# A change to a kernel

A Trainium2 kernel in raw Bass. Each change is traced through the code before it is run; then its result is given, and at the end why.

## The inputs

From the reference program:

~~~python
kernel_name = 'mk_seq_postln_d1_jaxref_r4_c9e7ab'
_drawn_inputs = setup_inputs
def setup_inputs(seed: int=0):
    np.random.seed(seed)
    _w = jnp.asarray
    def _L0_attn_setup():
        import jax, jax.numpy as jnp
        import numpy as np
        B, T, D_MODEL, D_STATE = (8, 512, 256, 64)
        key = jax.random.key(seed)
        ks = jax.random.split(key, 11)
        def lecun(k, shape):
            fan_in = shape[0]
            return jax.random.normal(k, shape, jnp.float32) / jnp.sqrt(jnp.float32(fan_in))
        return {'x': jax.random.normal(ks[0], (B, T, D_MODEL), jnp.float32), 'W_in': lecun(ks[1], (D_MODEL, D_STATE)), 'b_in': jnp.zeros((D_STATE,), jnp.float32), 'W_gate': lecun(ks[2], (D_MODEL, D_MODEL)), 'b_gate': jnp.zeros((D_MODEL,), jnp.float32), 'A': lecun(ks[3], (D_STATE, D_STATE)), 'Bm': lecun(ks[4], (D_STATE, D_STATE)), 'C': lecun(ks[5], (D_MODEL, D_STATE)), 'D': lecun(ks[6], (D_MODEL, D_STATE)), 'W_out': lecun(ks[7], (D_MODEL, D_MODEL)), 'b_out': jnp.zeros((D_MODEL,), jnp.float32)}
    _L0_attn_in = _L0_attn_setup()
    def _L0_ffn_setup():
        import jax, jax.numpy as jnp
        import numpy as np
        def _binarize(w):
            alpha = jax.lax.stop_gradient(jnp.mean(jnp.abs(w), axis=1, keepdims=True))
            bw = alpha * jnp.sign(w)
            return w + jax.lax.stop_gradient(bw - w)
        key = jax.random.key(seed)
        k1, k2, k3, k4, k5 = jax.random.split(key, 5)
        D, H = (256, 1024)
        x = jax.random.normal(k1, (64, 196, D), dtype=jnp.float32)
        w1 = jax.random.normal(k2, (H, D), dtype=jnp.float32) * 0.02
        b1 = jax.random.normal(k3, (H,), dtype=jnp.float32) * 0.02
        w2 = jax.random.normal(k4, (D, H), dtype=jnp.float32) * 0.02
        b2 = jax.random.normal(k5, (D,), dtype=jnp.float32) * 0.02
        return {'x': x, 'w1': w1, 'b1': b1, 'w2': w2, 'b2': b2}
    _L0_ffn_in = _L0_ffn_setup()
    _d = {'L0_attn_x': _L0_attn_in['x'], 'L0_attn_W_in': _L0_attn_in['W_in'], 'L0_attn_b_in': _L0_attn_in['b_in'], 'L0_attn_W_gate': _L0_attn_in['W_gate'], 'L0_attn_b_gate': _L0_attn_in['b_gate'], 'L0_attn_A': _L0_attn_in['A'], 'L0_attn_Bm': _L0_attn_in['Bm'], 'L0_attn_C': _L0_attn_in['C'], 'L0_attn_D': _L0_attn_in['D'], 'L0_attn_W_out': _L0_attn_in['W_out'], 'L0_attn_b_out': _L0_attn_in['b_out'], 'L0_ffn_w1': _L0_ffn_in['w1'], 'L0_ffn_b1': _L0_ffn_in['b1'], 'L0_ffn_w2': _L0_ffn_in['w2'], 'L0_ffn_b2': _L0_ffn_in['b2']}
    _x0 = _d['L0_attn_x']
    _d['L0_attn_x'] = jax.random.normal(jax.random.fold_in(jax.random.key(seed), 1), (2, 4096, 256), dtype=_x0.dtype)
    del _x0
    return _d
def setup_inputs(seed=0):
    import zlib
    import numpy as np
    out = dict(_drawn_inputs(seed))
    spreads = {'L0_attn_b_in': (0.0, 0.52), 'L0_attn_b_gate': (0.0, 0.727), 'L0_attn_b_out': (0.0, 0.1)}
    factors = {'L0_ffn_b1': 8.0, 'L0_ffn_b2': 2.923}
    for name, (base, spread) in spreads.items():
        noise = np.random.default_rng([zlib.crc32(name.encode()), seed]).standard_normal(out[name].shape)
        drawn = base * np.exp(spread * noise) if base else spread * noise
        out[name] = jnp.asarray(drawn.astype(out[name].dtype))
    for name, factor in factors.items():
        out[name] = (out[name] * factor).astype(out[name].dtype)
    return out
~~~

## The kernel

This version passes the check below. Parts that the changes do not touch are left out, as marked.

~~~python
from contextlib import ExitStack
import concourse.bass as bass
from concourse import mybir
F32 = mybir.dt.float32
F16 = mybir.dt.float16
F32R = mybir.dt.float32r
I32 = mybir.dt.int32
ALU = mybir.AluOpType
ACT = mybir.ActivationFunctionType
AX = mybir.AxisListType
P = 128
STEPS = 4
RING = 3
WARM = 40
LN_EPS = 1e-5
GUESS_TOLERANCE = 2.0 ** -18
X_SCALE = 1024.0
TOP = 2.0 ** 14
EXPONENT_BITS = 0x7F800000
def gated_rnn_ffn(nc, x, W_in, b_in, W_gate, b_gate, A, Bm, C, D, W_out, b_out, w1, b1, w2, b2, out):
    BATCH, T, DM = x.shape
    NS = A.shape[0]
    H = w1.shape[0]
    KD = DM // P
    HC = H // P
    CHUNKS = P // BATCH
    L = T // CHUNKS
    NB = L // STEPS
    N = STEPS * P
    T0 = L - WARM
    B0 = T0 // STEPS
    PREP = 9
    WHOLE_U = 3
    BEFORE = 5
    IN_PARTS = NB - 2
    GATE_ORDER = (9, 12, 15, 2, 5, 0, 1, 6, 7, 8, 3, 4, 10, 11, 13, 14)
    FIRST_Y = (WARM + 10 * STEPS + 3, WARM + 11 * STEPS + 1)
    FIRST_OUT = WARM + L - 7
# ... lines 39 to 41 left out
    def turned_at(t):
        return divmod(t + 2 * STEPS + 1, STEPS)
    def pieces_at(t):
        if t < WHOLE_U * STEPS or t in FIRST_Y or FIRST_OUT <= t < FIRST_OUT + STEPS:
            return 0
        return 1 if t < NB * STEPS - 7 else 2 if t < NB * STEPS - STEPS else 3
    def pieces_before(t):
        return sum(pieces_at(i) for i in range(t))
    def gate_half_done(g):
        return next((t for t in range(WARM + L) if pieces_before(t + 1) >= 6 * g + 6), WARM + L)
    x_rows = x.rearrange("b (c s) d -> (b c) s d", s=L)
    out_rows = out.rearrange("b (c s) d -> (b c) s d", s=L)
    with ExitStack() as ctx:
        def sb(name, shape, dt=F32):
            return ctx.enter_context(nc.sbuf_tensor(name, shape, dt))
        def sem(name):
            return ctx.enter_context(nc.semaphore(name))
        xT = sb("xT", [P, NB, KD, N])
        with nc.sbuf_tensor("gT_parts", [P, NB, KD, N], F32R) as gT_parts:
# ... lines 61 to 63 left out
        with nc.sbuf_tensor("w_in", [P, KD, P], F32) as w_in:
# ... lines 65 to 70 left out
        with nc.sbuf_tensor("w_pack", [P, KD, P], F32R) as w_pack:
            pass
        cd_hi = sb("cd_hi", [P, DM], F32R)
        w1s = sb("w1s", [P, HC, KD, P], F16)
# ... lines 75 to 77 left out
        b1_col = sb("b1_col", [P, HC])
        alpha1 = sb("alpha1", [P, HC])
# ... lines 80 to 89 left out
        with nc.sbuf_tensor("xg_hi", [P, 2, KD, N], F32R) as xg_hi, nc.sbuf_tensor("xg_lo", [P, 2, KD, N], F32R) as xg_lo:
# ... lines 91 to 97 left out
        with nc.sbuf_tensor("w_gate_hi", [P, KD, DM], F32R) as w_gate_hi, \
                nc.sbuf_tensor("w_gate_lo", [P, KD, DM], F32R) as w_gate_lo:
            pass
        hid = sb("hid", [P, 3, 2, N], F16)
# ... lines 102 to 106 left out
        bank = [ctx.enter_context(nc.psum_tensor(f"bank{i}", [P, N], F32)) for i in range(8)]
# ... lines 108 to 158 left out
        s_t = sem("gated_y_ready")
# ... lines 160 to 182 left out
        s_f1 = sem("hidden_product")
        s_gelu = sem("gelu_ready")
        s_hhi = sem("hidden_hi_ready")
        s_hlo = sem("hidden_lo_ready")
        s_f2 = sem("ffn_product")
# ... lines 188 to 204 left out
        def xrow_buf(slot):
            return gT[:, 6 + slot].rearrange("p k n -> p (k n)").rearrange("p (s d) -> p s d", d=DM)
        def parts_of(o):
            place, other = divmod(o - WHOLE_U, RING)
            if other:
                return xg_hi[:, 1], xg_lo[:, 1]
            return (gT_parts[:, 0], gT_parts[:, 1]) if place % 2 else (xg_hi[:, 0], xg_lo[:, 0])
        u_rest = hid[:, 2, 0, :].bitcast(F32)
        def pair_of(which):
            return bank[which][:, :].rearrange("p (e d) -> p e d", d=DM)
        def rows_of(buf, n):
            return buf[:, n].rearrange("p k n -> p (k n)").rearrange("p (s d) -> p s d", d=DM)
        x1T = xT[:, :, :, :].rearrange("p b k n -> p b (k n)").bitcast(F16).rearrange(
            "p b (q h s k r) -> p b q h s k r", q=2, h=2, s=2, k=KD)
        x1_parts = gT[:, :, :, :].rearrange("p b k n -> p b (k n)").bitcast(F16).rearrange(
# ... lines 220 to 229 left out
        gap = x1_rows[0:NS, 0, 0:P - BATCH].rearrange("p (b c) -> p b c", b=BATCH)
        ones = x1_rows[:, 2, 0:P]
        gap_max = small[0:NS, 0:1]
        gap_flag = small[0:NS, 1:2]
        bound = small[:, 2:2 + HC]
        bound_max = small[:, 10:11]
        bound_all = small[0:1, 11:12]
        inv_scale = small[:, 12:13]
        hid_scale = small[:, 13:14]
        bound_pow = small[:, 14:15]
        abs_b1 = small[:, 16:16 + HC]
        HALVES = (slice(0, NS), slice(NS, P))
        PAIRS = ((0, 1), (2, 3))
        HIDDEN_BANKS = (3, 4, 5)
        TURNED = 2
        def beside(n, half):
            return hu[HALVES[half], bass.ds(n * STEPS + (1 - half), STEPS), :]
        def y_bank(n, m):
            return bank[2 + m if n < 2 else 2]
        def out_bank(n, pair):
            return bank[(4 if n == 0 else 6) + pair]
        def due(b):
            return 0 <= b < NB
        block = ctx.enter_context(nc.Block())
        @block.sync
        def _(sp):
            for s in range(STEPS):
                sp.dma_start(xrow_buf(0)[:, s, :], x_rows[:, T0 + s, :]).then_inc(s_x0[s], 16)
            for o in range(1, RING):
                sp.dma_start(xrow_buf(o), x_rows[:, T0 + o * STEPS:T0 + (o + 1) * STEPS, :]).then_inc(s_xin[o], 16)
            for o in range(RING, NB):
                block_o = (B0 + o) % NB
                sp.wait_ge(s_xt, (o - RING + 1) * STEPS)
                sp.dma_start(xrow_buf(o % RING), x_rows[:, block_o * STEPS:(block_o + 1) * STEPS, :]
                             ).then_inc(s_xin[o % RING], 16)
                if o == RING + 1:
                    sp.dma_start(w1_stage, w1.rearrange("(j p) d -> p j d", p=P)).then_inc(s_w12, 16)
                if o == RING + 2:
                    sp.dma_start(w2_stage, w2.rearrange("(k p) h -> p k h", p=P)).then_inc(s_w12, 16)
            for i, (turned, rows) in enumerate((
                    (w1s[:, :, :, :].rearrange("p j k h -> p (j k) h"), w1_sgn.rearrange("p j d -> p (j d)")),
                    (w2s[:, :, :, :].rearrange("p k j d -> p (k j) d"), w2_sgn.rearrange("p k h -> p (k h)")))):
                sp.wait_ge(s_sgn, i + 1)
                sp.dma_start(turned, rows, transpose=True).then_inc(s_wt, 16)
            sp.wait_ge(s_gmm, (IN_PARTS - 1) * KD)
            sp.dma_start(x_load[:, :, :], x_rows[:, 0:STEPS, :]).then_inc(s_xl, 16)
            def load_x(b):
                sp.wait_ge(s_sum1, b * 2)
                sp.dma_start(x_load[:, :, :], x_rows[:, b * STEPS:(b + 1) * STEPS, :]).then_inc(s_xl, 16)
            def turn(b, pair):
                sp.wait_ge(s_xlo, b * 2 + pair + 1)
                sp.dma_start(x1T[:, b, pair].rearrange("p h s k r -> p (h s k) r"),
                             x1_parts[:, b, pair].rearrange("p h c -> p (h c)"), transpose=True).then_inc(s_xtd, 16)
            def store(b):
                sp.wait_ge(s_or, b + 1)
                sp.dma_start(out_rows[:, b * STEPS:(b + 1) * STEPS, :], rows_of(gT, b)).then_inc(s_st, 16)
# ... lines 286 to 303 left out
        def _(pool):
# ... lines 305 to 328 left out
            pool.tensor_tensor(w_pack[:, :, 0:NS], w_in[:, :, NS:P], w_pack[:, :, NS:P].bitcast(F32),
                               ALU.subtract).then_inc(s_wp, 1)
            pool.wait_ge(s_wb, 32)
            pool.wait_ge(s_umm, 1)
            pool.tensor_copy(w_gate_hi[:, :, :], w_gate[:, :, :]).then_inc(s_wgs, 1)
            pool.wait_ge(s_wgs, 1)
            pool.tensor_tensor(w_gate_lo[:, :, :], w_gate[:, :, :], w_gate_hi[:, :, :].bitcast(F32),
                               ALU.subtract).then_inc(s_wgs, 1)
            for o in range(WHOLE_U, NB):
                high, low = parts_of(o)
                j = (B0 + o) % NB
                for half in range(2):
                    at = slice(half * (N // 2), (half + 1) * (N // 2))
                    pool.wait_ge(s_xph, (o - WHOLE_U) * 2 + half + 1)
                    pool.tensor_tensor(low[:, :, at], xT[:, j, :, at], high[:, :, at].bitcast(F32),
                                       ALU.subtract).then_inc(s_xpl, 1)
            def hu_low(b, half):
                pool.wait_ge(s_huhi, b * 2 + half + 1)
                high, low = (hu_hi, hu_lo) if b > 0 else (y0_hu_hi, y0_hu_lo)
                pool.tensor_tensor(low[HALVES[half], :, :], beside(b, half), high[HALVES[half], :, :].bitcast(F32),
                                   ALU.subtract).then_inc(s_hulo, 1)
                pool.wait_ge(s_hulo, b * 2 + half + 1)
            def mix(b, m):
                pool.wait_ge(s_t, b * KD + m + 1)
                pool.tensor_tensor(gT[:, b, m, :], gT[:, b, m, :], xT[:, b, m, :], ALU.add).then_inc(s_ys, 1)
            def ys_low(b, m):
                pool.wait_ge(s_yhi, b * KD + m + 1)
                whole, high, low = (gT[:, b], ys_hi, ys_lo) if b > 0 else (y0_stage, y0_hi, y0_lo)
                pool.tensor_tensor(low[:, m, :], whole[:, m, :], high[:, m, :].bitcast(F32),
                                   ALU.subtract).then_inc(s_ylo, 1)
            def add_bias(b):
                pool.wait_ge(s_xl, b * 16 + 16)
                pool.tensor_tensor(x_load[:, :, :], x_load[:, :, :],
                                   half_b_out[:, None, :].broadcast_to([P, STEPS, DM]), ALU.add).then_inc(s_xb, 1)
            def residual(b):
                if b < TURNED:
                    pool.wait_ge(s_x1, b * 2 + 2)
                else:
                    pool.wait_ge(s_x1c, (b - TURNED + 1) * 2)
                    pool.wait_ge(s_xtd, (b - TURNED + 1) * 32)
                pool.tensor_tensor(rows_of(gT, b), x1_rows[:, :, :],
                                   b2_row[:, None, :].broadcast_to([P, STEPS, DM]), ALU.add).then_inc(s_x1b, 1)
            def first_rstd(b, pair):
                tiles = slice(2 * pair, 2 * pair + 2)
                pool.wait_ge(s_v1, b * 2 + pair + 1)
                pool.tensor_tensor(rstd1[:, tiles], moments[:, 0, tiles, 1], eps[:, tiles], ALU.add).then_inc(s_e1, 1)
                pool.wait_ge(s_e1, b * 2 + pair + 1)
                pool.tensor_tensor(rstd1[:, tiles], rstd1[:, tiles], neg_half[:, tiles], ALU.pow).then_inc(s_rs1, 1)
            def second_rstd(b, tiles, moments_done, steps_done):
                pool.wait_ge(s_v2, moments_done)
                pool.tensor_tensor(rstd2[:, b, tiles], moments[:, 1, tiles, 1], eps[:, tiles], ALU.add)
                pool.tensor_tensor(shift2[:, b, tiles], moments[:, 1, tiles, 0], neg_one[:, tiles],
                                   ALU.mult).then_inc(s_e2, 1)
                pool.wait_ge(s_e2, steps_done + 1)
                pool.tensor_tensor(rstd2[:, b, tiles], rstd2[:, b, tiles], neg_half[:, tiles], ALU.pow).then_inc(s_e2, 1)
                pool.wait_ge(s_e2, steps_done + 2)
                pool.tensor_tensor(shift2[:, b, tiles], shift2[:, b, tiles], rstd2[:, b, tiles],
                                   ALU.mult).then_inc(s_rs2, 1)
            ALL_TILES = slice(0, STEPS)
            def iteration(n):
# ... lines 389 to 409 left out
            def gate_x_low(place):
                pool.wait_ge(s_xgh[0], (place - BEFORE - 1) // 2 + 1)
                for k in range(KD):
                    pool.tensor_tensor(xg_lo[:, 0, k, :], xT[:, GATE_ORDER[place], k, :], xg_hi[:, 0, k, :].bitcast(F32),
                                       ALU.subtract).then_inc(s_xgl[0], 1)
            gate_x_low(6)
            pool.wait_ge(s_xgl[0], 2)
# ... lines 417 to 466 left out
        def _(act):
# ... lines 468 to 476 left out
            def gate(place, m):
# ... lines 478 to 487 left out
                nc.scalar.activation(gT[:, GATE_ORDER[place], m, :], bank[2 + m if place < BEFORE else m][:, :], ACT.Sigmoid,
                                     bias=b_gate_col[:, m:m + 1]).then_inc(s_g, 1)
            def u_copy(o, half):
                act.wait_ge(s_umm, o * 2 + half + 1)
                act.wait_ge(s_u, o * 2 + half)
                nc.scalar.activation(u_rest[NS:P, :], bank[4 + half][0:NS, 0:N // 2], ACT.Copy).then_inc(s_uc, 1)
            def sign_quarter(which, quarter):
                stage, sign = ((w1_stage, w1_sgn), (w2_stage, w2_sgn))[which]
                at = slice(quarter * 2, quarter * 2 + 2) if which == 0 else slice(None)
                cols = slice(None) if which == 0 else slice(quarter * (H // 4), (quarter + 1) * (H // 4))
                if quarter == 0:
                    act.wait_ge(s_w12, 32)
                done = nc.scalar.activation(sign[:, at, cols], stage[:, at, cols], ACT.Sign)
                if quarter == 3:
                    done.then_inc(s_sgn, 1)
            SIGN_STEPS = (28, 32, 34, 38, 40, 44, 46, 50)
# ... lines 504 to 534 left out
            def ys_high(b, m):
                act.wait_ge(s_ys, b * KD + m + 1)
                if m == 0 and b > 0:
                    act.wait_ge(s_omm, b * 2)
                nc.scalar.activation(ys_hi[:, m, :], gT[:, b, m, :], ACT.Copy).then_inc(s_yhi, 1)
            def x1_hi(b, pair):
                if b < TURNED:
                    act.wait_ge(s_x1t, b * 2 + pair + 1)
                    high = x1T[:, b, pair, 0].rearrange("p s k r -> p (s k r)")
                else:
                    act.wait_ge(s_x1, b * 2 + pair + 1)
                    high = x1_parts[:, b, pair, 0]
                nc.scalar.activation(high, bank[6 + pair][:, :], ACT.Copy, scale=X_SCALE).then_inc(s_xhi, 1)
            def x1_copy(b, pair):
                act.wait_ge(s_xlo, b * 2 + pair + 1)
                act.wait_ge(s_x1b, b)
                nc.scalar.activation(x1_rows[:, 2 * pair:2 * pair + 2, :], pair_of(6 + pair), ACT.Copy).then_inc(s_x1c, 1)
            def hu_high(b, half):
                if half == 0 and b > 1:
                    act.wait_ge(s_ymm, b * KD)
                elif half == 0:
                    act.wait_ge(s_gmm, IN_PARTS * KD)
                nc.scalar.activation(hu_hi[HALVES[half], :, :], beside(b, half), ACT.Copy).then_inc(s_huhi, 1)
            def hidden_gelu(b, c):
                which = HIDDEN_BANKS[c % 3]
                act.wait_ge(s_f1, b * HC + c + 1)
                nc.scalar.activation(bank[which][:, :], bank[which][:, :], ACT.Gelu, bias=b1_col[:, c:c + 1],
                                     scale=alpha1[:, c:c + 1]).then_inc(s_gelu, 1)
            def hidden_hi(b, c):
                act.wait_ge(s_gelu, b * HC + c + 1)
                if b > 0 or c >= 3:
                    act.wait_ge(s_f2, b * HC + c - 2 if c >= 3 else b * HC + (-1, 0, -2)[c])
                nc.scalar.activation(hid[:, c % 3, 0, :], bank[HIDDEN_BANKS[c % 3]][:, :], ACT.Copy,
                                     scale=hid_scale[:, 0:1]).then_inc(s_hhi, 1)
            def second_norm(b, t):
                act.wait_ge(s_rs2, b + 1)
                done = nc.scalar.activation(rows_of(gT, b)[:, t, :], rows_of(gT, b)[:, t, :], ACT.Identity,
                                            bias=shift2[:, b, t:t + 1], scale=rstd2[:, b, t:t + 1])
                if t == STEPS - 1:
                    done.then_inc(s_or, 1)
            def iteration(n):
                if due(n - 3):
                    second_norm(n - 3, 1)
                if due(n - 1):
                    hidden_gelu(n - 1, 6)
                    hidden_hi(n - 1, 6)
                    hidden_gelu(n - 1, 7)
                if due(n - 3):
                    second_norm(n - 3, 2)
                if due(n - 1):
                    hidden_hi(n - 1, 7)
                if due(n + 3):
                    hu_high(n + 3, 0)
                    hu_high(n + 3, 1)
                if due(n):
                    hidden_gelu(n, 0)
# ... lines 591 to 650 left out
            hidden_gelu(0, 5)
            ys_high(2, 1)
            x1_hi(1, 0)
            hidden_hi(0, 5)
            x1_hi(1, 1)
            for n in range(1, NB - 1):
                iteration(n)
            for c in (6, 7):
                hidden_gelu(NB - 2, c)
                hidden_hi(NB - 2, c)
            hidden_gelu(NB - 1, 0)
            second_norm(NB - 4, 1)
            hidden_hi(NB - 1, 0)
            hidden_gelu(NB - 1, 1)
            second_norm(NB - 4, 2)
            hidden_hi(NB - 1, 1)
            hidden_gelu(NB - 1, 2)
            hidden_hi(NB - 1, 2)
            hidden_gelu(NB - 1, 3)
            hidden_hi(NB - 1, 3)
            second_norm(NB - 4, 3)
            for c in range(4, HC):
                hidden_gelu(NB - 1, c)
                hidden_hi(NB - 1, c)
            act.wait_ge(s_last_shift, 1)
            for t in range(2):
                done = nc.scalar.activation(rows_of(gT, NB - 1)[:, t, :], rows_of(gT, NB - 1)[:, t, :], ACT.Identity,
                                            bias=shift2[:, NB - 1, t:t + 1], scale=rstd2[:, NB - 1, t:t + 1])
            done.then_inc(s_or, 1)
        @block.tensor
        def _(pe):
            def transpose_step(o, s):
                if s % 2 == 0 and o > 0:
                    pe.wait_ge(s_xtr, (o - 1) * 2 + s // 2 + 1)
                if s == 0 and o > 0:
                    pe.wait_ge(s_xin[o % RING], 16 * (o // RING + (1 if o % RING else 0)))
                for k in range(KD):
                    at = (s % 2 * KD + k) * P
                    done = nc.tensor.transpose(bank[s // 2][:, at:at + P], xrow_buf(o % RING)[:, s, k * P:(k + 1) * P],
                                               ident[:, :])
                done.then_inc(s_xt, 1)
            def u_whole(o, half):
                j = (B0 + o) % NB
                pe.wait_ge(s_xtr, o * 2 + half + 1)
                for k in range(KD):
                    done = nc.tensor.matmul(bank[4 + half][:, 0:N // 2], w_in[:, k, :],
                                            xT[:, j, k, half * (N // 2):(half + 1) * (N // 2)],
                                            start=(k == 0), stop=(k == KD - 1))
                done.then_inc(s_umm, 1)
            def u_part(o, half, part):
                pe.wait_ge((s_xph, s_xpl)[part], (o - WHOLE_U) * 2 + half + 1)
                for k in range(KD):
                    done = nc.tensor.matmul(bank[4 + half][:, 0:N // 2], w_pack[:, k, :],
                                            parts_of(o)[part][:, k, half * (N // 2):(half + 1) * (N // 2)],
                                            start=(part == 0 and k == 0), stop=(part == 1 and k == KD - 1))
                if part == 1:
                    done.then_inc(s_umm, 1)
            def scan_step(t, parity, done_sem):
                nc.tensor.matmul(bank[6 + parity][:, 0:P], w_rec[:, :], hu[:, t, :],
                                 start=True, stop=True).then_inc(done_sem, 1)
            def keep_warm(products, cols):
                for i in range(products):
                    nc.tensor.matmul(bank[7][:, 0:cols], zeros[:, 0:P], zeros[:, 0:cols], start=True, stop=True)
# ... lines 714 to 726 left out
            def gate_product(place, m, k):
                if k == 0:
                    pe.wait_ge(s_g, place * KD - KD + m + 1)
                done = nc.tensor.matmul(bank[m][:, :], w_gate[:, k, m * P:(m + 1) * P], xT[:, GATE_ORDER[place], k, :],
                                        start=(k == 0), stop=(k == KD - 1))
                if k == KD - 1:
                    done.then_inc(s_gmm, 1)
# ... lines 734 to 753 left out
            def y_of(n, m, done_sem):
                cols = slice(m * P, (m + 1) * P)
                high, low = (hu_hi, hu_lo) if n > 0 or done_sem is s_again else (y0_hu_hi, y0_hu_lo)
                parts = ((cd_hi, high), (cd_lo, high), (cd_hi, low))
                for i, (w, rows) in enumerate(parts):
                    done = nc.tensor.matmul(y_bank(n, m)[:, :], w[:, cols], rows[:, :, :].rearrange("p s r -> p (s r)"),
                                            start=(i == 0), stop=(i == len(parts) - 1))
                done.then_inc(done_sem, 1)
            def y_products(n, m):
                if n == 0:
                    pe.wait_ge(s_prep, 10)
                pe.wait_ge(s_hulo, n * 2 + 2)
                if n == 2 and m == 0:
                    pe.wait_ge(s_ys, KD + 1)
                elif (n, m) in ((2, 1), (3, 0)):
                    pe.wait_ge(s_ys, n * KD + m)
                elif n > 1:
                    pe.wait_ge(s_t, n * KD + m)
                y_of(n, m, s_ymm)
            def out_of(n, tile, done_sem=None):
                pair, e = divmod(tile, 2)
                rows = slice(tile * P, (tile + 1) * P)
                high, low = (ys_hi, ys_lo) if n > 0 or done_sem is s_again else (y0_hi, y0_lo)
                parts = [(ys, w, k) for k in range(KD)
                         for ys, w in ((high[:, k, rows], w_out_hi), (high[:, k, rows], w_out_lo),
                                       (low[:, k, rows], w_out_hi))]
                for i, (ys, w, k) in enumerate(parts):
                    done = nc.tensor.matmul(out_bank(n, pair)[:, e * DM:(e + 1) * DM], ys, w[:, k, :],
                                            start=(i == 0), stop=(i == len(parts) - 1))
                if e == 1:
                    done.then_inc(s_omm if done_sem is None else done_sem, 1)
            def out_products(n, pair):
                pe.wait_ge(s_ylo, n * KD + KD)
                if n <= TURNED:
                    pe.wait_ge(s_xlo, n * 2 - 1 + pair)
                else:
                    pe.wait_ge(s_x1c, (n - TURNED) * 2 - 1 + pair)
                for tile in PAIRS[pair]:
                    out_of(n, tile)
            def prepare_rows(s):
                if s == 0:
# ... lines 795 to 802 left out
                    pe.wait_ge(s_prep, 4)
                    nc.tensor.transpose(bank[4][0:1, 0:P], bound_max, ident[:, :]).then_inc(s_mt, 1)
                if s == 3:
                    pe.wait_ge(s_m1, 1)
# ... lines 807 to 862 left out
            def gate_half(place, m):
                for k in range(KD):
                    gate_product(place, m, k)
            for i in range(pieces_before(WARM + L), IN_PARTS * KD * 6):
                gate_piece(i)
            pe.wait_ge(s_cmp, 3)
            nc.tensor.matmul(bank[2][0:1, 0:1], gap_flag, ones[0:NS, 0:1], start=True, stop=True).then_inc(s_cnt, 1)
            gate_half(14, 0)
            pe.wait_ge(s_flag, 1)
            differ = pe.value_load(flag_i[0:1, 0:1], min_val=0, max_val=NS)
            with pe.If(differ):
# ... lines 874 to 881 left out
                pe.wait_ge(s_redo, 2 + 5 * KD)
                for tile in range(STEPS):
                    out_of(0, tile, s_again)
            def x1_transposes(n, pair):
                pe.wait_ge(s_x1, n * 2 + pair + 1)
                for e in range(2):
                    for k in range(KD):
                        at = (e * KD + k) * P
                        done = nc.tensor.transpose(bank[6 + pair][:, at:at + P],
                                                   x1_rows[:, 2 * pair + e, k * P:(k + 1) * P], ident[:, :])
                done.then_inc(s_x1t, 1)
            def hidden(n, c):
                which = HIDDEN_BANKS[c % 3]
                if c == 0 and n < TURNED:
                    pe.wait_ge(s_xlo, n * 2 + 2)
                elif c == 0:
                    pe.wait_ge(s_xtd, (n - TURNED + 1) * 32)
                if n == 0 and c == 0:
                    pe.wait_ge(s_ys, 2 * KD)
                if n > 0 or c >= 3:
                    pe.wait_ge(s_hlo, n * HC + c - 2 if c >= 3 else n * HC + (-1, 0, -2)[c])
                for k in range(KD):
                    for part in range(2):
                        done = nc.tensor.matmul(bank[which][:, :], w1s[:, c, k, :],
                                                x1T[:, n, :, part, :, k, :],
                                                start=(k == 0 and part == 0), stop=(k == KD - 1 and part == 1))
                done.then_inc(s_f1, 1)
            def ffn_out(n, c):
                pe.wait_ge(s_hlo, n * HC + c + 1)
                for tile in range(STEPS):
                    if c == 0 and n > 0 and tile % 2 == 0:
                        pe.wait_ge(s_r2, n * 2 - 1 + tile // 2)
                    for part in range(2):
                        done = nc.tensor.matmul(bank[tile // 2][:, tile % 2 * DM:(tile % 2 + 1) * DM],
                                                hid[:, c % 3, part, tile * P:(tile + 1) * P],
                                                w2s[:, :, c, :], start=(c == 0 and part == 0 and tile % 2 == 0),
                                                stop=(c == HC - 1 and part == 1 and tile % 2 == 1))
                    if n == NB - 1 and c == HC - 1 and tile == 1:
                        done.then_inc(s_f2_first, 1)
                done.then_inc(s_f2, 1)
            def iteration(n):
                if due(n + 2):
                    y_products(n + 2, 1)
                if due(n + 1):
                    out_products(n + 1, 1)
                if due(n):
                    hidden(n, 0)
                if due(n - 1):
                    ffn_out(n - 1, 5)
                    ffn_out(n - 1, 6)
                    ffn_out(n - 1, 7)
                if due(n):
                    hidden(n, 1)
                    hidden(n, 2)
                    hidden(n, 3)
                if due(n + 3):
                    y_products(n + 3, 0)
                if due(n):
                    ffn_out(n, 0)
                    hidden(n, 4)
                    ffn_out(n, 1)
                    hidden(n, 5)
                    ffn_out(n, 2)
                    ffn_out(n, 3)
                    hidden(n, 6)
                if due(n + 2):
                    out_products(n + 2, 0)
# ... lines 949 to 966 left out
            out_products(1, 1)
            hidden(0, 3)
            ffn_out(0, 0)
            hidden(0, 4)
            ffn_out(0, 1)
            ffn_out(0, 2)
            hidden(0, 5)
            y_products(3, 0)
            x1_transposes(1, 0)
            x1_transposes(1, 1)
            ffn_out(0, 3)
            hidden(0, 6)
            ffn_out(0, 4)
            out_products(2, 0)
            hidden(0, 7)
            for n in range(1, NB - 1):
                iteration(n)
            ffn_out(NB - 2, 5)
            hidden(NB - 1, 0)
            ffn_out(NB - 2, 6)
            hidden(NB - 1, 1)
            ffn_out(NB - 2, 7)
            hidden(NB - 1, 2)
            hidden(NB - 1, 3)
            hidden(NB - 1, 4)
            ffn_out(NB - 1, 0)
            ffn_out(NB - 1, 1)
            hidden(NB - 1, 5)
            ffn_out(NB - 1, 2)
            hidden(NB - 1, 6)
            ffn_out(NB - 1, 3)
            hidden(NB - 1, 7)
            for c in range(4, HC):
                ffn_out(NB - 1, c)
        @block.vector
        def _(dve):
            def x_out(o, half):
                j = (B0 + o) % NB
                dve.wait_ge(s_xt, o * STEPS + half * 2 + 2)
                at = half * (N // 2)
                nc.vector.tensor_copy(xT[:, j, :, at:at + N // 2].rearrange("p k (s r) -> p s k r", r=P),
                                      bank[half][:, :].rearrange("p (s k r) -> p s k r", s=2, k=KD)).then_inc(s_xtr, 1)
            def x_high(o, half):
                j = (B0 + o) % NB
                place, other = divmod(o - WHOLE_U, RING)
                dve.wait_ge(s_xtr, o * 2 + half + 1)
                if other == 0 and place > 1 and half == 0:
                    dve.wait_ge(s_gmm, (place - 1) * KD)
                at = slice(half * (N // 2), (half + 1) * (N // 2))
                nc.vector.tensor_copy(parts_of(o)[0][:, :, at], xT[:, j, :, at]).then_inc(s_xph, 1)
            def u_out(o, half):
                j = (B0 + o) % NB
                steps = hu[NS:P, j * STEPS + half * 2:j * STEPS + half * 2 + 2, :].rearrange("p s r -> p (s r)")
                product = bank[4 + half][NS:P, 0:N // 2]
                if o < WHOLE_U:
                    dve.wait_ge(s_umm, o * 2 + half + 1)
                    nc.vector.tensor_scalar(steps, product, b_in_col[NS:P, :], None, ALU.add).then_inc(s_u, 1)
                else:
                    dve.wait_ge(s_uc, (o - WHOLE_U) * 2 + half + 1)
                    nc.vector.scalar_tensor_tensor(out=steps, in0=product, scalar=b_in_col[NS:P, :], in1=u_rest[NS:P, :],
                                                   op0=ALU.add, op1=ALU.add).then_inc(s_u, 1)
            def gate_x_hi(place):
                slot = place % 2
                if place > BEFORE:
                    dve.wait_ge(s_gmm, (place - 1) * KD)
                nc.vector.tensor_copy(xg_hi[:, slot, :, :], xT[:, GATE_ORDER[place], :, :]).then_inc(s_xgh[slot], 1)
            def gate_x_lo(place):
                dve.wait_ge(s_xgh[1], (place - BEFORE) // 2 + 1)
                nc.vector.tensor_tensor(xg_lo[:, 1, :, :], xT[:, GATE_ORDER[place], :, :], xg_hi[:, 1, :, :].bitcast(F32),
                                        ALU.subtract).then_inc(s_xgl[1], KD)
            x_out(0, 0)
            dve.wait_ge(s_bin, 16)
# ... lines 1039 to 1072 left out
            def first_y_high(half):
                dve.wait_ge(s_h, 1 + WARM + STEPS)
                dve.wait_ge(s_sgn, 2)
                nc.vector.tensor_copy(y0_hu_hi[HALVES[half], :, :], beside(0, half)).then_inc(s_huhi, 1)
# ... lines 1077 to 1086 left out
            nc.vector.tensor_tensor(w_out_lo[:, :, :], w_out_stage, w_out_hi[:, :, :].bitcast(F32),
                                    ALU.subtract).then_inc(s_wsplit, 1)
            dve.wait_ge(s_wsplit, 2)
            nc.vector.memset(ones, 1.0)
            dve.wait_ge(s_const, 3)
            for k in range(KD):
                nc.vector.tensor_scalar(diag[:, k, :], ident[:, :], alpha2[:, k:k + 1], 1.0 / H, ALU.mult,
                                        ALU.mult).then_inc(s_dg, 1)
            nc.vector.scalar_tensor_tensor(out=abs_b1, in0=b1_col[:, :], scalar=-1.0, in1=b1_col[:, :], op0=ALU.mult,
                                           op1=ALU.max).then_inc(s_prep, 1)
            dve.wait_ge(s_prep, 2)
            nc.vector.tensor_tensor(bound, alpha1[:, :], abs_b1, ALU.add).then_inc(s_prep, 1)
            dve.wait_ge(s_prep, 3)
            nc.vector.tensor_reduce(bound_max, bound, AX.X, ALU.max).then_inc(s_prep, 1)
            nc.vector.tensor_scalar(alpha1[:, :], alpha1[:, :], 1.0 / (DM * X_SCALE), None, ALU.mult).then_inc(s_prep, 1)
            gate_x_hi(9)
            nc.vector.tensor_scalar(half_b_out[:, :], half_b_out[:, :], 0.5, None, ALU.mult).then_inc(s_hb, 1)
            dve.wait_ge(s_cdp, 1)
            nc.vector.tensor_copy(cd_hi[:, :], bank[2][:, 0:DM]).then_inc(s_cd, 1)
            dve.wait_ge(s_cd, 1)
            nc.vector.tensor_tensor(cd_lo[:, :], bank[2][:, 0:DM], cd_hi[:, :].bitcast(F32), ALU.subtract).then_inc(s_cd, 1)
            dve.wait_ge(s_mt, 1)
            nc.vector.tensor_reduce(bound_all, bank[4][0:1, 0:P], AX.X, ALU.max).then_inc(s_m1, 1)
# ... lines 1110 to 1116 left out
            dve.wait_ge(s_prep, 7)
            nc.vector.tensor_scalar(inv_scale, bound_pow, 1.0 / TOP, None, ALU.mult).then_inc(s_prep, 1)
            dve.wait_ge(s_prep, 8)
            nc.vector.reciprocal(hid_scale, inv_scale).then_inc(s_prep, 1)
            dve.wait_ge(s_a2p, 1)
            nc.vector.tensor_scalar(alpha2_row[:, :], bank[3][:, 0:DM], inv_scale, None, ALU.mult).then_inc(s_prep, 1)
            gate_x_hi(11)
            gate_x_lo(11)
            def less_x(n, m):
                dve.wait_ge(s_ymm, n * KD + m + 1)
                nc.vector.tensor_tensor(y_bank(n, m)[:, :], y_bank(n, m)[:, :], xT[:, n, m, :],
                                        ALU.subtract).then_inc(s_yd, 1)
            def gate_y(n, m):
                dve.wait_ge(s_yd, n * KD + m + 1)
                nc.vector.tensor_tensor(gT[:, n, m, :], y_bank(n, m)[:, :], gT[:, n, m, :], ALU.mult).then_inc(s_t, 1)
            def early_gate(n, m):
                dve.wait_ge(s_yd, n * KD + m + 1)
                nc.vector.tensor_tensor(y_bank(n, m)[:, :], y_bank(n, m)[:, :], gT[:, n, m, :], ALU.mult).then_inc(s_t, 1)
            def early_mix(n, m):
                dve.wait_ge(s_t, n * KD + m + 1)
                nc.vector.tensor_tensor(gT[:, n, m, :], y_bank(n, m)[:, :], xT[:, n, m, :], ALU.add).then_inc(s_ys, 1)
            def first_gate(m):
                dve.wait_ge(s_yd, m + 1)
                nc.vector.tensor_tensor(y_bank(0, m)[:, :], y_bank(0, m)[:, :], gT[:, 0, m, :], ALU.mult).then_inc(s_t, 1)
            def first_mix(m):
                dve.wait_ge(s_t, m + 1)
                nc.vector.tensor_tensor(y0_stage[:, m, :], y_bank(0, m)[:, :], xT[:, 0, m, :], ALU.add).then_inc(s_ys, 1)
            def first_high(m):
                dve.wait_ge(s_ys, m + 1)
                nc.vector.tensor_copy(y0_hi[:, m, :], y0_stage[:, m, :]).then_inc(s_yhi, 1)
# ... lines 1147 to 1157 left out
            dve.wait_ge(s_h, 1 + WARM + L)
            nc.vector.tensor_tensor(gap, end_state, guess, ALU.subtract).then_inc(s_cmp, 1)
            dve.wait_ge(s_cmp, 1)
            nc.vector.tensor_reduce(gap_max, gap, AX.XY, ALU.max, apply_absolute_value=True).then_inc(s_cmp, 1)
# ... lines 1162 to 1167 left out
            with dve.If(differ):
# ... lines 1169 to 1182 left out
                for m in range(KD):
                    y = y_bank(0, m)[:, :]
                    dve.wait_ge(s_again, m + 1)
                    nc.vector.tensor_tensor(y, y, xT[:, 0, m, :], ALU.subtract).then_inc(s_redo, 1)
                    dve.wait_ge(s_redo, 3 + 5 * m)
                    nc.vector.tensor_tensor(y, y, gT[:, 0, m, :], ALU.mult).then_inc(s_redo, 1)
                    dve.wait_ge(s_redo, 4 + 5 * m)
                    nc.vector.tensor_tensor(redo_stage[:, m, :], y, xT[:, 0, m, :], ALU.add).then_inc(s_redo, 1)
# ... lines 1191 to 1193 left out
                    nc.vector.tensor_tensor(ys_lo[:, m, :], redo_stage[:, m, :], ys_hi[:, m, :].bitcast(F32),
                                            ALU.subtract).then_inc(s_redo, 1)
                dve.wait_ge(s_again, KD + 2)
            nc.vector.tensor_copy(small[:, 31:32], inv_scale).then_inc(s_done, 1)
            nc.vector.tensor_copy(small[:, 30:31], inv_scale).then_inc(s_scale, 1)
            def out_pair(n, pair):
                return out_bank(n, pair)[:, :].rearrange("p (e d) -> p e d", d=DM)
            def first_sum(n, pair):
                dve.wait_ge(s_omm, n * 2 + pair + 1)
                dve.wait_ge(s_xb, n + 1)
                nc.vector.scalar_tensor_tensor(out=out_pair(n, pair), in0=x_load[:, 2 * pair:2 * pair + 2, :], scalar=2.0,
                                               in1=out_pair(n, pair), op0=ALU.mult, op1=ALU.add).then_inc(s_sum1, 1)
            def first_spread(n, pair):
                dve.wait_ge(s_sum1, n * 2 + pair + 1)
                for e in range(2):
                    done = nc.vector.bn_stats(stats[:, 0, 2 * pair + e, :], out_bank(n, pair)[:, e * DM:(e + 1) * DM])
                done.then_inc(s_sp1, 1)
            def first_moments(n, pair):
                dve.wait_ge(s_sp1, n * 2 + pair + 1)
                for t in PAIRS[pair]:
                    done = nc.vector.bn_aggr(moments[:, 0, t, :], stats[:, 0, t, :])
                done.then_inc(s_v1, 1)
            def first_norm(n, pair):
                dve.wait_ge(s_rs1, n * 2 + pair + 1)
                if n < TURNED and n > 0:
                    dve.wait_ge(s_x1b, n)
                for e in range(2):
                    t = 2 * pair + e
                    row = out_bank(n, pair)[:, e * DM:(e + 1) * DM]
                    done = nc.vector.tensor_scalar(x1_rows[:, t, :] if n < TURNED else row, row,
                                                   moments[:, 0, t, 0:1], rstd1[:, t:t + 1], ALU.subtract, ALU.mult)
                done.then_inc(s_x1, 1)
            def x1_lo(n, pair):
                dve.wait_ge(s_xhi, n * 2 + pair + 1)
                if n < TURNED:
                    high, low = (x1T[:, n, pair, h].rearrange("p s k r -> p (s k r)") for h in range(2))
                else:
                    high, low = (x1_parts[:, n, pair, h] for h in range(2))
                nc.vector.scalar_tensor_tensor(out=low, in0=bank[6 + pair][:, :], scalar=X_SCALE, in1=high,
                                               op0=ALU.mult, op1=ALU.subtract).then_inc(s_xlo, 1)
            def hidden_lo(n, c):
                dve.wait_ge(s_hhi, n * HC + c + 1)
                nc.vector.scalar_tensor_tensor(out=hid[:, c % 3, 1, :], in0=bank[HIDDEN_BANKS[c % 3]][:, :],
                                               scalar=hid_scale[:, 0:1], in1=hid[:, c % 3, 0, :], op0=ALU.mult,
                                               op1=ALU.subtract).then_inc(s_hlo, 1)
            def ffn_scale(n, pair):
                dve.wait_ge(s_f2, n * HC + HC)
                nc.vector.tensor_tensor(pair_of(pair), pair_of(pair),
                                        alpha2_row[:, None, :].broadcast_to([P, 2, DM]), ALU.mult).then_inc(s_scaled, 1)
            def second_sum(n, pair):
                rows = rows_of(gT, n)[:, 2 * pair:2 * pair + 2, :]
                dve.wait_ge(s_x1b, n + 1)
                dve.wait_ge(s_scaled, n * 2 + pair + 1)
                nc.vector.tensor_tensor(rows, pair_of(pair), rows, ALU.add).then_inc(s_r2, 1)
            def second_spread(n, pair):
                dve.wait_ge(s_r2, n * 2 + pair + 1)
                if pair == 0 and n > 0:
                    dve.wait_ge(s_v2, n)
                for t in PAIRS[pair]:
                    done = nc.vector.bn_stats(stats[:, 1, t, :], rows_of(gT, n)[:, t, :])
                done.then_inc(s_sp2, 1)
            def second_moments(n):
                dve.wait_ge(s_sp2, n * 2 + 2)
                if n > 0:
                    dve.wait_ge(s_rs2, n)
                for t in range(STEPS):
                    done = nc.vector.bn_aggr(moments[:, 1, t, :], stats[:, 1, t, :])
                done.then_inc(s_v2, 1)
# ... lines 1262 to 1349 left out
            x1_lo(1, 0)
            hidden_lo(0, 5)
            gate_y(3, 0)
            x1_lo(1, 1)
            for n in range(1, NB - 1):
                iteration(n)
            hidden_lo(NB - 2, 6)
            second_moments(NB - 3)
            hidden_lo(NB - 2, 7)
            hidden_lo(NB - 1, 0)
            ffn_scale(NB - 2, 0)
            hidden_lo(NB - 1, 1)
            second_sum(NB - 2, 0)
            ffn_scale(NB - 2, 1)
            second_sum(NB - 2, 1)
            hidden_lo(NB - 1, 2)
            second_spread(NB - 2, 0)
            hidden_lo(NB - 1, 3)
            second_spread(NB - 2, 1)
            hidden_lo(NB - 1, 4)
            second_moments(NB - 2)
            for c in range(5, HC):
                hidden_lo(NB - 1, c)
            def last_scale(pair):
                dve.wait_ge(s_f2_first if pair == 0 else s_f2, 1 if pair == 0 else NB * HC)
                if pair == 1:
                    dve.wait_ge(s_x1b, NB)
                nc.vector.tensor_tensor(pair_of(0) if pair == 0 else x1_rows[:, 2:4, :], pair_of(pair),
                                        alpha2_row[:, None, :].broadcast_to([P, 2, DM]), ALU.mult).then_inc(s_scaled, 1)
            def last_moments(pair):
                if pair == 0:
                    dve.wait_ge(s_rs2, NB - 1)
                dve.wait_ge(s_sp2, NB * 2 - 1 + pair)
                for t in PAIRS[pair]:
                    done = nc.vector.bn_aggr(moments[:, 1, t, :], stats[:, 1, t, :])
                done.then_inc(s_v2, 1)
            last_scale(0)
            last_scale(1)
            second_sum(NB - 1, 0)
            second_spread(NB - 1, 0)
            last_moments(0)
            dve.wait_ge(s_last_sum, 1)
            for t in PAIRS[1]:
                done = nc.vector.bn_stats(stats[:, 1, t, :], rows_of(gT, NB - 1)[:, t, :])
            done.then_inc(s_sp2, 1)
            last_moments(1)
            dve.wait_ge(s_last_root, 1)
            nc.vector.scalar_tensor_tensor(out=shift2[:, NB - 1, 0:2], in0=moments[:, 1, 0:2, 0], scalar=-1.0,
                                           in1=rstd2[:, NB - 1, 0:2], op0=ALU.mult, op1=ALU.mult).then_inc(s_last_shift, 1)
            dve.wait_ge(s_last_root, 2)
            for t in PAIRS[1]:
                row = rows_of(gT, NB - 1)[:, t, :]
                done = nc.vector.tensor_scalar(row, row, moments[:, 1, t, 0:1], rstd2[:, NB - 1, t:t + 1],
                                               ALU.subtract, ALU.mult)
            done.then_inc(s_or_last, 1)
_INS = ['L0_attn_x', 'L0_attn_W_in', 'L0_attn_b_in', 'L0_attn_W_gate', 'L0_attn_b_gate', 'L0_attn_A', 'L0_attn_Bm',
        'L0_attn_C', 'L0_attn_D', 'L0_attn_W_out', 'L0_attn_b_out', 'L0_ffn_w1', 'L0_ffn_b1', 'L0_ffn_w2', 'L0_ffn_b2']
def kernel(**inputs):
# ... lines 1408 to 1413 left out
    for name in _INS:
        a = _np.ascontiguousarray(inputs[name])
        arrays[f"in_{name}"] = a
        args.append(nc.dram_tensor(f"in_{name}", a.shape, _mybir.dt.from_np(a.dtype), kind="ExternalInput").ap())
    shape = arrays["in_L0_attn_x"].shape
    args.append(nc.dram_tensor("out_rows", shape, _mybir.dt.float32, kind="ExternalOutput").ap())
# ... lines 1420 to 1423 left out
~~~

## The check

Each version is built for the chip and then run in the instruction-level simulator with its race detector on. The run must end, and the outputs must be finite and agree with the reference within bounds. A version can fail by a data race, a semaphore race, a deadlock, NaN or inf, wrong values, a read of memory that it has not written, or a refusal by the build. The simulator fills memory that was never written with NaN and refuses most reads of bytes that still belong to an earlier tile.

## Change 1, to the kernel above

~~~diff
--- before.py
+++ after.py
@@ -248,6 +248,8 @@
             return bank[2 + m if n < 2 else 2]
         def out_bank(n, pair):
             return bank[(4 if n == 0 else 6) + pair]
+        def last_bank(half):
+            return bank[HIDDEN_BANKS[(HC - 1) % 3]] if half == 0 else bank[2]
         def due(b):
             return 0 <= b < NB
         block = ctx.enter_context(nc.Block())
@@ -566,6 +568,19 @@
                     act.wait_ge(s_f2, b * HC + c - 2 if c >= 3 else b * HC + (-1, 0, -2)[c])
                 nc.scalar.activation(hid[:, c % 3, 0, :], bank[HIDDEN_BANKS[c % 3]][:, :], ACT.Copy,
                                      scale=hid_scale[:, 0:1]).then_inc(s_hhi, 1)
+            def last_gelu(half):
+                cols = slice(half * (N // 2), (half + 1) * (N // 2))
+                rows = last_bank(half)[:, 0:N // 2]
+                act.wait_ge(s_f1, NB * HC + half)
+                nc.scalar.activation(rows, rows, ACT.Gelu, bias=b1_col[:, HC - 1:HC],
+                                     scale=alpha1[:, HC - 1:HC]).then_inc(s_gelu, 1)
+            def last_hi(half):
+                cols = slice(half * (N // 2), (half + 1) * (N // 2))
+                act.wait_ge(s_gelu, NB * HC + half)
+                if half == 0:
+                    act.wait_ge(s_f2, NB * HC - 3)
+                nc.scalar.activation(hid[:, (HC - 1) % 3, 0, cols], last_bank(half)[:, 0:N // 2], ACT.Copy,
+                                     scale=hid_scale[:, 0:1]).then_inc(s_hhi, 1)
             def second_norm(b, t):
                 act.wait_ge(s_rs2, b + 1)
                 done = nc.scalar.activation(rows_of(gT, b)[:, t, :], rows_of(gT, b)[:, t, :], ACT.Identity,
@@ -669,9 +684,12 @@
             hidden_gelu(NB - 1, 3)
             hidden_hi(NB - 1, 3)
             second_norm(NB - 4, 3)
-            for c in range(4, HC):
+            for c in range(4, HC - 1):
                 hidden_gelu(NB - 1, c)
                 hidden_hi(NB - 1, c)
+            for half in range(2):
+                last_gelu(half)
+                last_hi(half)
             act.wait_ge(s_last_shift, 1)
             for t in range(2):
                 done = nc.scalar.activation(rows_of(gT, NB - 1)[:, t, :], rows_of(gT, NB - 1)[:, t, :], ACT.Identity,
@@ -906,9 +924,22 @@
                                                 x1T[:, n, :, part, :, k, :],
                                                 start=(k == 0 and part == 0), stop=(k == KD - 1 and part == 1))
                 done.then_inc(s_f1, 1)
+            def last_hidden(half):
+                if half == 0:
+                    pe.wait_ge(s_hlo, NB * HC - 3)
+                else:
+                    pe.wait_ge(s_t, NB * KD)
+                for k in range(KD):
+                    for part in range(2):
+                        done = nc.tensor.matmul(last_bank(half)[:, 0:N // 2], w1s[:, HC - 1, k, :],
+                                                x1T[:, NB - 1, half, part, :, k, :],
+                                                start=(k == 0 and part == 0), stop=(k == KD - 1 and part == 1))
+                done.then_inc(s_f1, 1)
             def ffn_out(n, c):
                 pe.wait_ge(s_hlo, n * HC + c + 1)
                 for tile in range(STEPS):
+                    if n == NB - 1 and c == HC - 1 and tile == 2:
+                        pe.wait_ge(s_hlo, NB * HC + 1)
                     if c == 0 and n > 0 and tile % 2 == 0:
                         pe.wait_ge(s_r2, n * 2 - 1 + tile // 2)
                     for part in range(2):
@@ -995,7 +1026,8 @@
             ffn_out(NB - 1, 2)
             hidden(NB - 1, 6)
             ffn_out(NB - 1, 3)
-            hidden(NB - 1, 7)
+            for half in range(2):
+                last_hidden(half)
             for c in range(4, HC):
                 ffn_out(NB - 1, c)
         @block.vector
@@ -1236,6 +1268,12 @@
                 nc.vector.scalar_tensor_tensor(out=hid[:, c % 3, 1, :], in0=bank[HIDDEN_BANKS[c % 3]][:, :],
                                                scalar=hid_scale[:, 0:1], in1=hid[:, c % 3, 0, :], op0=ALU.mult,
                                                op1=ALU.subtract).then_inc(s_hlo, 1)
+            def last_lo(half):
+                cols = slice(half * (N // 2), (half + 1) * (N // 2))
+                dve.wait_ge(s_hhi, NB * HC + half)
+                nc.vector.scalar_tensor_tensor(out=hid[:, (HC - 1) % 3, 1, cols], in0=last_bank(half)[:, 0:N // 2],
+                                               scalar=hid_scale[:, 0:1], in1=hid[:, (HC - 1) % 3, 0, cols],
+                                               op0=ALU.mult, op1=ALU.subtract).then_inc(s_hlo, 1)
             def ffn_scale(n, pair):
                 dve.wait_ge(s_f2, n * HC + HC)
                 nc.vector.tensor_tensor(pair_of(pair), pair_of(pair),
@@ -1368,8 +1406,10 @@
             second_spread(NB - 2, 1)
             hidden_lo(NB - 1, 4)
             second_moments(NB - 2)
-            for c in range(5, HC):
+            for c in range(5, HC - 1):
                 hidden_lo(NB - 1, c)
+            for half in range(2):
+                last_lo(half)
             def last_scale(pair):
                 dve.wait_ge(s_f2_first if pair == 0 else s_f2, 1 if pair == 0 else NB * HC)
                 if pair == 1:
~~~

### Trace

1. Hunks, in order.
   - `last_bank(half)`: names bank 4 for half 0 (`HIDDEN_BANKS[7 % 3]`) and bank 2 for half 1.
   - ACT `last_gelu`, `last_hi`: work on 256 columns of those banks and half of `hid` slot 1; use `s_f1`, `s_gelu`, `s_f2`, `s_hhi`.
   - ACT tail: the loop stops at c=6, then runs the two halves.
   - PE `last_hidden`: replaces `hidden(15, 7)`; waits on `s_hlo` or `s_t`, increments `s_f1`.
   - `ffn_out`: an added wait on `s_hlo` at block 15, c=7, tile 2.
   - PE tail: two `last_hidden` calls.
   - DVE `last_lo`: half of `hid` slot 1 part 1; waits `s_hhi`, increments `s_hlo`.
   - DVE tail: the loop runs c=5,6, then two `last_lo` calls.

2. Constants. `x` is (2, 4096, 256), so CHUNKS=64, L=64, NB=16, N=512, KD=2, H=1024, HC=8 and NB*HC=128. Slot (HC-1)%3 is 1.

3. Semaphore `s_f1`. Each `hidden(n, c)` adds one. Blocks 0 to 14 give 120 and block 15 c=0..6 gives 127. `last_hidden(0)` makes 128 and `last_hidden(1)` makes 129. `act.wait_ge(s_f1, NB * HC + half)` asks for 128 and 129, each exact. The earlier wait for c=6 asks for 120+6+1=127, unchanged.

4. Semaphores `s_gelu` and `s_hhi`. Both stand at 127 after c=6, and the two halves make 128 and 129. `last_hi(half)` waits `s_gelu` at 128+half and `last_lo(half)` waits `s_hhi` at 128+half. Both agree, and ACT is the only engine that increments either in the printed code.

5. Semaphore `s_hlo`. DVE runs c=5, then 6, leaving 127; `last_lo(0)` gives 128 and `last_lo(1)` gives 129. `ffn_out(15, 7)` waits for 15*8+7+1=128, which now means half 0 only. Does any tile read half 1 too early? Tiles 0 and 1 read columns 0..255, which is half 0. At tile 2 the added `pe.wait_ge(s_hlo, NB * HC + 1)` asks for 129, before columns 256..511 are read. `ffn_out(15, 6)` waits 127, as before.

6. Column mapping of the hidden product. `x1T` is `p b q h s k r`, and the full product uses `x1T[:, n, :, part, :, k, :]`, columns ordered q, s, r, thus tile 2q+s. The half product uses `x1T[:, NB - 1, half, part, :, k, :]`: q=half, shape [P, 2, 128], 256 columns, against an output of 256 columns. Half 0 is tiles 0,1 and half 1 is tiles 2,3, which matches `cols` in `last_hi` and `last_lo`. The weight operand `w1s[:, 7, k, :]` and the bias and scale column HC-1 belong to c=7. Values agree.

7. Bank 4, half 0. The former contents are from `hidden(15, 4)`, last read by `hidden_lo(15, 4)`, which takes `s_hlo` to 125. `pe.wait_ge(s_hlo, NB * HC - 3)` is 125, equal to the replaced 120+7-2. The first matmul has `start=True`, which clears written bits across the bank; nothing live remains there. It accumulates four products over columns 0..255, and only those are read later.

8. Bank 2, half 1: the new placement. Who holds bank 2 at that time? `y_bank(n, m)` is bank 2 for every n ≥ 2. Its last user is `gate_y(15, 1)` on DVE, which reads bank 2 and increments `s_t`. `s_t` gets one increment per (n, m): `y_products` at n=15, m=1 waits for `n * KD + m`=31, and `mix(15, 1)` waits for 32. So `pe.wait_ge(s_t, NB * KD)`=32 is met only after `gate_y(15, 1)` completes. The in-place `less_x(15, 1)` comes before it through `s_yd`. The other printed bank 2 uses (`cd`, the flag count, gates, the redo branch) are setup. The ffn banks are 0 and 1, `out_bank` is 6 and 7 for n ≥ 1, and hidden banks are 3 to 5. No engine shares bank 2 with these matmuls.

9. Collisions between engines on one bank. ACT may run `last_gelu(0)` in bank 4 while PE writes bank 2; different banks. `last_lo(0)` reads bank 4 after `last_hi(0)`, and ACT by then may be in bank 2, after `s_f1`=129. ACT's `last_hi(0)` and `last_gelu(0)` are ordered by the `s_gelu` wait. PE, after half 1, goes to banks 0 and 1. No pair meets.

10. `hid` slot 1. Its last reader is `ffn_out(15, 4)`, which takes `s_f2` to 125. `last_hi(0)` waits `NB * HC - 3`=125. Does `last_hi(1)` lack that wait? It follows on the same ACT queue, which the Trainium skill calls strict FIFO, and the queue already stood at 125. For part 1, `last_lo` waits `s_hhi` ≥ 128, raised by an ACT instruction behind the 125 wait. Covered for both parts and both halves.

11. Could anything hang? PE order: `ffn_out(15, 3)`, `last_hidden(0)`, `last_hidden(1)`, `ffn_out(15, 4..7)`. `last_hidden(0)` needs `hidden_lo(15, 4)`, whose `hidden_hi` needs `s_f2`=122, after `ffn_out(15, 1)`: issued earlier. `last_hidden(1)` needs `gate_y(15, 1)`, whose result already feeds `out_products(15, ...)` through `s_ys` and `s_ylo`=32, ahead in PE order. `last_hi(0)` needs `ffn_out(15, 4)`, which needs only `s_hlo`=125. At tile 2 the wait for 129 needs `last_lo(1)`, which depends on `last_hidden(1)`, already issued. DVE reaches `last_scale(0)` after `last_lo(1)`, so nothing in front waits on `s_f2_first`. No cycle.

12. The tail after. `s_f2_first` still rides tile 1's last matmul, before the added wait; `s_f2` still ends at 128, as `last_scale(1)` expects. `last_scale(0)` touches bank 0 while PE may finish bank 1.

13. Operand legality. ACT reads and writes fp32 PSUM in place, contiguous; `last_lo` has one PSUM input and one SBUF F16 input with an SBUF output; the matmul outputs lie in one bank. The unused `cols` in `last_gelu` has no effect.

14. Weighing. No count, slot, column or bank disagrees. The riskiest new access is the half-1 product written into bank 2, closed by `pe.wait_ge(s_t, NB * KD)`, with the tile-2 wait on `s_hlo` 129 next. The forecast is that the version passes.

Verdict before the run: it passes the check (chance of passing: 93 in 100).

### Result

The version passed the check. It also gave the right result on a Trainium2 chip.

## Why change 1 passed

A near version failed with a data race:

~~~text
PsumBankConflict: PSUM bank conflict (core 0): DVE READ(bank4) and the earlier Activation WRITE(bank4) both use PSUM bank 4, partitions 0-31, and nothing orders them: the earlier instruction is Activation instruction #607 and engine DVE is only synchronized with Activation instructions through #606.
Prior Instruction I-2318 : ACT Activation wait:S[hidden_product]>=128 out=[dt.float32@bank4_set+256:[[512, 128], [1, 256]]] in=[dt.float32@bank4_set+256:[[512, 128], [1, 256]], dt.float32@b1_col_set+7:[[8, 128], [1, 1]], dt.float32@alpha1_set+7:[[8, 128], [1, 1]], 0] func=ActivationFunctionType.Gelu  update:S[gelu_ready]++1
[cut]
~~~

From that version to this one:

~~~diff
--- before.py
+++ after.py
@@ -249,4 +249,6 @@
         def out_bank(n, pair):
             return bank[(4 if n == 0 else 6) + pair]
+        def last_bank(half):
+            return bank[HIDDEN_BANKS[(HC - 1) % 3]] if half == 0 else bank[2]
         def due(b):
             return 0 <= b < NB
@@ -569,6 +571,6 @@
             def last_gelu(half):
                 cols = slice(half * (N // 2), (half + 1) * (N // 2))
-                rows = bank[HIDDEN_BANKS[(HC - 1) % 3]][:, cols]
-                act.wait_ge(s_f1, NB * HC)
+                rows = last_bank(half)[:, 0:N // 2]
+                act.wait_ge(s_f1, NB * HC + half)
                 nc.scalar.activation(rows, rows, ACT.Gelu, bias=b1_col[:, HC - 1:HC],
                                      scale=alpha1[:, HC - 1:HC]).then_inc(s_gelu, 1)
@@ -578,5 +580,5 @@
                 if half == 0:
                     act.wait_ge(s_f2, NB * HC - 3)
-                nc.scalar.activation(hid[:, (HC - 1) % 3, 0, cols], bank[HIDDEN_BANKS[(HC - 1) % 3]][:, cols], ACT.Copy,
+                nc.scalar.activation(hid[:, (HC - 1) % 3, 0, cols], last_bank(half)[:, 0:N // 2], ACT.Copy,
                                      scale=hid_scale[:, 0:1]).then_inc(s_hhi, 1)
             def second_norm(b, t):
@@ -923,4 +925,15 @@
                                                 start=(k == 0 and part == 0), stop=(k == KD - 1 and part == 1))
                 done.then_inc(s_f1, 1)
+            def last_hidden(half):
+                if half == 0:
+                    pe.wait_ge(s_hlo, NB * HC - 3)
+                else:
+                    pe.wait_ge(s_t, NB * KD)
+                for k in range(KD):
+                    for part in range(2):
+                        done = nc.tensor.matmul(last_bank(half)[:, 0:N // 2], w1s[:, HC - 1, k, :],
+                                                x1T[:, NB - 1, half, part, :, k, :],
+                                                start=(k == 0 and part == 0), stop=(k == KD - 1 and part == 1))
+                done.then_inc(s_f1, 1)
             def ffn_out(n, c):
                 pe.wait_ge(s_hlo, n * HC + c + 1)
@@ -1014,5 +1027,6 @@
             hidden(NB - 1, 6)
             ffn_out(NB - 1, 3)
-            hidden(NB - 1, 7)
+            for half in range(2):
+                last_hidden(half)
             for c in range(4, HC):
                 ffn_out(NB - 1, c)
@@ -1258,5 +1272,5 @@
                 cols = slice(half * (N // 2), (half + 1) * (N // 2))
                 dve.wait_ge(s_hhi, NB * HC + half)
-                nc.vector.scalar_tensor_tensor(out=hid[:, (HC - 1) % 3, 1, cols], in0=bank[HIDDEN_BANKS[(HC - 1) % 3]][:, cols],
+                nc.vector.scalar_tensor_tensor(out=hid[:, (HC - 1) % 3, 1, cols], in0=last_bank(half)[:, 0:N // 2],
                                                scalar=hid_scale[:, 0:1], in1=hid[:, (HC - 1) % 3, 0, cols],
                                                op0=ALU.mult, op1=ALU.subtract).then_inc(s_hlo, 1)
~~~

The change splits the last hidden product into two halves that ScalarE and VectorE work on in turn. The place most likely to break is the overlap of the two: after `last_hi(0)` raises `s_hhi` to 128, `last_lo(0)` on VectorE reads half 0 while ScalarE goes on to `last_gelu(1)`.

In the near version both halves lay in bank 4: `rows = bank[HIDDEN_BANKS[(HC - 1) % 3]][:, cols]`. Its message names the pair: the ScalarE Gelu on `bank4_set+256`, which is half 1, and a VectorE read of bank 4. VectorE was synchronised only through #606, the instruction before the Gelu #607. The columns differ, but the bank and partitions 0-31 are the same.

Here `last_bank(half)` puts half 1 in bank 2, so `last_lo(0)` in bank 4 and `last_gelu(1)` in bank 2 never meet. Bank 2 is free because `pe.wait_ge(s_t, NB * KD)` asks for 32, which `gate_y(15, 1)` supplies after its read of bank 2.

The deciding rule, from the message and the PSUM page of the Trainium skill: two engines on one bank and 32-partition quadrant must be ordered, whatever the columns. The skill measures such overlaps as errors on trn2; the near version on a chip is not run.

The trace in hindsight. The forecast was right. Step 9 decided it, with step 8: it places `last_lo(0)` in bank 4 while ScalarE is in bank 2, the very overlap that failed in the near version.

Step 8's waits of 31 and 32 recount correctly. Its list of the other bank 2 uses leaves out `y_bank(0, 0)` and `y_bank(1, 0)`, which serve the first two blocks and do not change its conclusion. 

Steps 8 and 11 rest partly on left-out lines: the calls of `gate_y(15, 1)` and `mix(15, 1)` lie in the omitted VectorE and Pool iterations. The result settles that they are reached.

To carry over. When a product is split so that one engine reads the first half while another works on the second, check that the halves lie in different PSUM banks or different 32-partition quadrants, and that a wait covers the last user of the bank borrowed.
